# A change to a kernel

A Trainium2 kernel in raw Bass. Each change is traced through the code before it is run; then its result is given, and at the end why.

## The inputs

From the reference program:

~~~python
kernel_name = 'mk_decoder_preln_d1_seqx_r4_814e47'
~~~

The reference program's inputs, by name, type and shape:

~~~text
x: float32 [4, 512, 512]
ctx_2048: float32 [4, 512, 512]
L0_attn_w_qkv: float32 [512, 8192]
L0_attn_w_z: float32 [512, 4096]
L0_attn_w_b: float32 [512, 32]
L0_attn_w_a: float32 [512, 32]
L0_attn_w_out: float32 [4096, 512]
L0_attn_conv_w: float32 [8192, 4]
L0_attn_dt_bias: float32 [32]
L0_attn_A_log: float32 [32]
L0_attn_norm_weight: float32 [128]
L0_xattn_Wh: float32 [4, 128, 128]
L0_xattn_wg_w: float32 [512, 512]
L0_xattn_wo_w: float32 [512, 512]
L0_xattn_gn_gamma: float32 [512]
L0_xattn_gn_beta: float32 [512]
L0_ffn_w_fc: float32 [1280, 512]
L0_ffn_w_proj: float32 [512, 1280]
~~~

## The kernel

This version passes the check below. Parts that the changes do not touch are left out, as marked.

~~~python
from contextlib import ExitStack
import concourse.bass as bass
import numpy as np
from concourse import mybir
P = 128
F32 = mybir.dt.float32
F16 = mybir.dt.float16
BF16 = mybir.dt.bfloat16
I32 = mybir.dt.int32
ALU = mybir.AluOpType
ACT = mybir.ActivationFunctionType
B, S, D = 4, 512, 512
HK, HV, HD = 16, 32, 128
KS = 4
FF = 1280
XH = D // HD
KT = D // P
NT = B * S // P
NC = S // P
G = HK
GV = HV // HK
ROUND = 4
ITERS = G * B
ROUNDS = ITERS // ROUND
# ... lines 25 to 30 stand in the diff
QN = 5
Q_NEGDEC, Q_DEC, Q_BETA, Q_BEND, Q_CDEC = range(QN)
# ... lines 33 to 40 stand in the diff
C_L2 = C_POW + 64
C_RMS = C_L2 + NC
C_KPOW = C_RMS + NC
C_END = C_KPOW + 2 * NC
# ... lines 45 to 47 left out
def shape_constants():
# ... lines 49 to 65 left out
    for h in range(XH):
# ... lines 67 to 69 left out
        rows = np.cumsum(gam ** (-np.arange(S, dtype=np.float64)))
# ... lines 71 to 73 left out
def at(n, per, k):
    q, r = n
    return q * (ROUND * per) + (r * per + k)
def first(n):
    return isinstance(n[0], int) and n[0] * ROUND + n[1] == 0
def back(n, d):
    return n[0], n[1] - d
def wait(eng, sem, value):
    if not isinstance(value, int) or value > 0:
        eng.wait_ge(sem, value)
def chunk(ap, c):
    return ap[:, c * P:(c + 1) * P]
def bc(ap, n, axis=1):
# ... lines 87 to 93 stand in the diff
        xs, xn = sb("x", [P, NT, D]), sb("xn", [P, 4, D])
        stats, mv, veps, rstd = sb("stats", [P, NT, 6]), sb("mv", [P, NT, 2]), sb("veps", [P, NT]), sb("rstd", [P, NT])
        w, dt, al, ea = sb("w", [P, KT, 2 * HV]), sb("dt", [P, HV]), sb("al", [P, HV]), sb("ea", [P, HV])
        pab = sb("pab", [2 * HV, NT * P])
        av, t1, t2, u, g, w1, l1, be, q, eend, eg = (sb(n, [P, NT, HV]) for n in ("a", "t1", "t2", "u", "g", "w1", "l1", "be", "q", "eend", "eg"))
        er = sb("er", [HV, NT, P])
        turn = [ctx.enter_context(nc.psum_tensor(f"h_turn{i}", [P, KT, P], F32)) for i in range(2)]
        pp = [ctx.enter_context(nc.psum_tensor(f"h_pp{i}", [P, NT, HV], F32)) for i in range(2)]
        psab = ctx.enter_context(nc.psum_tensor("h_psab", [P, NT, 2 * HV], F32))
        pss = [ctx.enter_context(nc.psum_tensor(f"h_ps{i}", [P, NT, HV], F32)) for i in range(2)] + [pp[0]]
        PARTS = (0, 1, 2, 4, 8, NT)
# ... lines 105 to 112 left out
        def spread(q_index, b):
            return tabs[:, :, b, q_index * GV * NC:(q_index + 1) * GV * NC].rearrange("p g (h c) -> p g h c", c=NC)
        def gathered(src, b):
            return src[:, b * NC:(b + 1) * NC, :].rearrange("p c (g h) -> p g h c", h=GV)
        @block.sync
        def _(sp):
            for i in range(len(PARTS) - 1):
                src = a["x"][PARTS[i]:PARTS[i + 1]].rearrange("t p n -> p t n")
# ... lines 121 to 127 stand in the diff
            sp.wait_ge(loaded, 64)
        @block.tensor
        def _(pe):
# ... lines 131 to 137 left out
            def project(b):
# ... lines 139 to 150 left out
            def sum_over(i, m):
                nc.tensor.matmul(pss[i][:, :, :], cons[:, m:m + P], g[:, :, :], start=True, stop=True).then_inc(sums, 1)
# ... lines 153 to 173 left out
        def _(pool):
            nc.gpsimd.memset(er[:, :, 0:1], 0.0).then_inc(starts_zeroed, 1)
            pool.wait_ge(cons_loaded, 32)
            for t in range(NT):
# ... lines 178 to 180 left out
                nc.gpsimd.tensor_tensor(rstd[:, t:t + 1], veps[:, t:t + 1], cons[:, C_POW:C_POW + 1], ALU.pow).then_inc(rstd_done, 1)
# ... lines 182 to 236 left out
        def _(act):
            act.dma_start(cons[:, :], a["cons"]).then_inc(cons_loaded, 16)
            act.dma_start(nw[:, :], a["nw"]).then_inc(cons_loaded, 16)
# ... lines 240 to 242 left out
            def take(t):
                act.wait_ge(turned, t + 1)
                nc.scalar.activation(xT[:, :, t * P:(t + 1) * P], turn[t % 2][:, :, :], ACT.Copy).then_inc(taken, 1)
            def take_projected(b):
                act.wait_ge(p_done, b + 1)
                nc.scalar.activation(pab[:, b * S:(b + 1) * S], pp[b % 2][0:2 * HV, :, :], ACT.Copy).then_inc(p_taken, 1)
# ... lines 249 to 258 left out
            nc.scalar.activation(q[:, :, :], psab[:, :, 0:HV], ACT.Exp, scale=-1.0).then_inc(act_chain, 1)
            act.wait_ge(chain, G_STEP)
            nc.scalar.activation(eg[:, :, :], g[:, :, :], ACT.Exp).then_inc(act_chain, 1)
            for b in range(B):
                act.wait_ge(e_turned, b + 1)
                nc.scalar.activation(er[:, b * NC:(b + 1) * NC, 1:P], turn[b % 2][0:HV, :, 1:P], ACT.Copy).then_inc(rows_ready, 1)
            nc.scalar.activation(eend[:, :, :], pss[1][:, :, :], ACT.Exp).then_inc(act_chain, 1)
            act.wait_ge(sums, 2)
            for b in range(B):
                nc.scalar.activation(spread(Q_DEC, b), gathered(pss[0], b), ACT.Exp).then_inc(act_chain, 1)
# ... lines 269 to 275 stand in the diff
        sems = lambda n, k=GV: [sem(f"{n}{i}") for i in range(k)]
        many = lambda n, k, s, d=F32: [sb(f"{n}{i}", s, d) for i in range(k)]
        cb, decay, ident = many("conv", 2, [P, S]), sb("decay", [P, GV, S]), sb("ident", [P, S])
        vraw, vn = sb("vraw", [P, GV, S]), many("vn", 2, [P, NC, GV * NC, 32])
        kf, kn = sb("kf", [P, NC, NC, 32]), many("kn", 2, [P, NC, NC, 32])
        qT, kT = many("qT", 3, [P, S]), many("kT", 3, [P, S])
        tabm = many("tabm", 4, [P, QN * GV * NC])
# ... lines 283 to 288 left out
        dm, em = sb("dm", [P, GV * S], F16), many("em", 2, [P, GV * S], F16)
        zm, zr, imd = many("zm", LEVELS, [P, GV * S], F16), sb("zr", [P, GV * S], F16), sb("imd", [P, GV * S], F16)
        tt = [many(f"tt{i}_", GV, [P, S]) for i in range(2)]
# ... lines 292 to 300 stand in the diff
        tz, te = (ctx.enter_context(nc.psum_tensor(f"d_{n}", [P, S], F32)) for n in ("tz", "te"))
        psa = ctx.enter_context(nc.psum_tensor("d_psa", [P, S], F32))
        psb = ctx.enter_context(nc.psum_tensor("d_psb", [P, S], F32))
        ids_ready, zm_set = sem("ids_ready"), sem("zm_set")
        projected, tap0, taps, silued = (sem(n) for n in ("projected", "tap0", "taps", "silued"))
# ... lines 306 to 309 left out
        q_moved, q_squares, eq_ready = sem("q_moved"), sem("q_squares"), sem("eq_ready")
# ... lines 311 to 316 left out
        s_done, o_done, s_ready, o_ready, o_squares = (sem(n) for n in ("s_done", "o_done", "s_ready", "o_ready", "o_squares"))
        or_ready, o_scaled, gated, o_flipped, stored, kk_copied = (sem(n) for n in ("or_ready", "o_scaled", "gated", "o_flipped", "stored", "kk_copied"))
# ... lines 319 to 322 left out
        def long_slots(eng, slot):
            for u in range(ITERS + 3):
                slot((u // ROUND, u % ROUND), u < ITERS, 1 <= u <= ITERS, 2 <= u <= ITERS + 1, u >= 3)
        def count(n, before=0):
            return at(back(n, before), 1, 1)
        def nth(n, group, k, before=0):
            place = POSITION[group][k]
            if isinstance(place, int):
                return at(back(n, before), len(POSITION[group]), place)
            u = at(back(n, before), 1, 1)
# ... lines 333 to 340 stand in the diff
                return t[:, q * GV * NC:(q + 1) * GV * NC]
            if c is None:
# ... lines 343 to 356 left out
        def packed(bank, l, first=0, size=S):
# ... lines 358 to 376 left out
        TILE = ("k", "q", "v0", "v1", "z0", "z1")
        def bank(name):
            return ring[RING_BANK[name]]
        def conv_of(name):
            return cb[CONV_BUFFER[name]]
        def free(eng, n, name, order, place, freed, lag):
            slot_, v = back(n, -lag[name]), order.index(name)
            for _ in range(3 * len(order)):
# ... lines 385 to 389 left out
                if place[order[v]] == place[name] and (not isinstance(unit[0], int) or 0 <= unit[0] * ROUND + unit[1] < ITERS):
# ... lines 391 to 394 left out
        def _(sp):
# ... lines 396 to 402 stand in the diff
                wait(sp, gam_ready, at(back(n, 1), GV, GV))
# ... lines 404 to 438 stand in the diff
                    if j < 4:
                        sp.wait_ge(projected, nth(n, "projected", j))
# ... lines 441 to 447 stand in the diff
                if left <= 2:
# ... lines 449 to 455 stand in the diff
                    sp.wait_ge(early_loaded, 32)
                    sp.dma_start(xT[:, :, 3 * S:4 * S], wout[:, KT:2 * KT, :]).then_inc(early_loaded, 16)
            def store_v(m):
                sp.wait_ge(v_flipped, at(m, 2, 1))
                wait(sp, v_moved, at(back(m, 1), 80, 80))
                for a in range(NC):
                    sp.dma_start(v_dram[m[1] % 2].rearrange("b i a n -> a i b n")[a],
# ... lines 463 to 469 left out
            def load_k(n):
                sp.wait_ge(k_moved, at(n, 80, 64))
                wait(sp, ks_ready, at(back(n, 2), GV, GV))
                sp.dma_start(kn[n[1] % 2][:, :, :, :].rearrange("p a c j -> p (a c j)"),
                             k_dram[n[1] % 2].rearrange("b i a n -> (b i) (a n)")).then_inc(k_moved, 16)
            def load_v(m):
                sp.wait_ge(v_moved, at(m, 80, 64))
# ... lines 477 to 496 stand in the diff
            slot((ROUNDS, 1), False, False, True, True)
            slot((ROUNDS, 2), False, False, False, True)
            sp.wait_ge(stored, STORES * ITERS)
        @block.gpsimd
        def _(pool):
            nc.gpsimd.tensor_copy(by_chunk(ident), bc(cons[:, C_ID:C_ID + P], NC)).then_inc(ids_ready, 1)
            def table(n):
                q, r = n
                if isinstance(q, int):
                    src = tabs[:, q * (ROUND // B) + r // B, r % B, :]
                else:
                    src = tabs[:, bass.ds(q * (ROUND // B) + r // B, 1), r % B, :].rearrange("p a n -> p (a n)")
                nc.gpsimd.tensor_copy(tabm[r % 4][:, :], src).then_inc(tab_ready, 1)
            def k_norm(n):
                pool.wait_ge(k_squares, at(n, NC, NC))
                nc.gpsimd.tensor_tensor(rkt[:, :], kss[:, :], cons[:, C_L2:C_L2 + NC], ALU.add).then_inc(rk_ready, 1)
# ... lines 513 to 542 left out
            def e_first(n, h):
                e0 = by_chunk(half(em[n[1] % 2], h))
                pool.wait_ge(e0_ready, nth(n, "e0_ready", h))
                nc.gpsimd.tensor_tensor(e0, e0, bc(cons[:, C_ID:C_ID + P], NC), ALU.add).then_inc(e0_ready, 1)
            def q_norm(n):
                pool.wait_ge(q_squares, at(n, NC, NC))
                nc.gpsimd.tensor_tensor(eq[n[1] % 4][:, :], qss[:, :], cons[:, C_RMS:C_RMS + NC], ALU.add).then_inc(eq_ready, 1)
            def b_full(n, h):
# ... lines 551 to 553 left out
                nc.gpsimd.tensor_tensor(bf[h][:, :], kks[:, :], gam[h][:, :], ALU.mult).then_inc(bf_ready, 1)
            def p_full(m, h):
# ... lines 556 to 558 left out
                nc.gpsimd.tensor_tensor(pT[m[1] % 2][h][:, :], kqs[:, :], gamc[m[1] % 2][h][:, :], ALU.mult).then_inc(p_ready, 1)
# ... lines 560 to 571 left out
            def o_norm(s):
                pool.wait_ge(o_squares, at(s, GV * NC, GV * NC))
# ... lines 574 to 585 left out
            def weigh(part):
                w = xT[:, :, (2 + part) * S:(3 + part) * S]
                pool.wait_ge(early_loaded, 32 + 16 * part)
                nc.gpsimd.tensor_tensor(w, w, nw[:, 0:1].unsqueeze(1).to_broadcast([P, KT, S]), ALU.mult).then_inc(early_weighed, 1)
            def slot(n, project, invert, recur, finish):
                m, s, f = back(n, 1), back(n, 2), back(n, 3)
                if n[0] * ROUND + n[1] == ITERS - 1 + 2:
                    weigh(0)
                if recur:
                    p_full(s, 1)
                    p_full(s, 0)
                    i_minus_d(s, 0)
                if invert:
                    b_low(m, 0)
                    e_first(m, 0)
                if project:
                    table(n)
                if recur:
                    decayed_keys(s, 0)
                if invert:
                    e_masked(m, 1)
                if recur:
                    i_minus_d(s, 1)
                if invert:
                    e_first(m, 1)
                if project:
                    gate_beta(n, 1)
                if invert:
                    b_low(m, 1)
                if project:
                    gate_beta(n, 0)
                    gate_strict(n, 1)
                if finish:
                    o_norm(f)
                    o_gate(f, 0)
                    o_gate(f, 1)
                if project:
                    k_norm(n)
                    gate_strict(n, 0)
                    b_full(n, 0)
                if n[0] * ROUND + n[1] == ITERS - 1 + 2:
                    weigh(1)
                if project:
                    b_full(n, 1)
                    e_masked(n, 0)
                if invert:
                    decayed_keys(m, 1)
                if recur:
                    q_norm(s)
            long_slots(pool, slot)
        @block.tensor
        def _(pe):
# ... lines 638 to 709 left out
            def refine(m, h):
                i2, dst = m[1] % 2, (tz, td)[h]
# ... lines 712 to 738 left out
            def solve(s, c):
# ... lines 740 to 746 left out
                for h in range(GV):
                    right = vn[i2][:, :, h * NC, :] if c == 0 else chunk(rr, h)
                    dst = by_block(chunk(psa, h)) if c == 0 else chunk(psa, h)
# ... lines 750 to 768 left out
            def head_start(n, i):
                if n[0] * ROUND + n[1] == ITERS - 1:
# ... lines 771 to 774 left out
                    for piece in range(SPREAD * i // 15, SPREAD * (i + 1) // 15 if i < 15 - 1 else EARLY):
                        if piece == 4 * KT:
                            pe.wait_ge(early_weighed, 2)
                        early_product(nc, acc, xT, piece)
            def slot(n, project, invert, recur, finish):
# ... lines 780 to 869 left out
            long_slots(pe, slot)
        @block.vector
        def _(dve):
            for l in range(LEVELS):
                nc.vector.tensor_copy(zm[l][:, :].rearrange("p (a n) -> p a n", n=P), bc(cons[:, C_ID:C_ID + P], GV * NC)).then_inc(zm_set, 1)
            def convolve(n, j, d):
                c = conv_of(TILE[j])
                if d == 1:
# ... lines 878 to 884 stand in the diff
                    dve.wait_ge(ids_ready, 1)
# ... lines 886 to 888 left out
                nc.vector.tensor_tensor_scan(gam[h][:, :], decay[:, h, :], ident[:, :], 0.0, ALU.mult, ALU.add).then_inc(gam_ready, 1)
            def flip_v(m):
                dve.wait_ge(silued, nth(m, "silued", 2))
                dve.wait_ge(silued, nth(m, "silued", 3))
                wait(dve, v_moved, at(back(m, 1), 80, 64))
# ... lines 894 to 900 stand in the diff
                wait(dve, k_squares, at(back(n, 1), NC, NC))
                nc.vector.transpose(kf[:, :, :, :], kT[third(n)][:, :].rearrange("p (c b j) -> p b c j", c=NC, b=NC)).then_inc(k_flipped, 1)
# ... lines 903 to 909 stand in the diff
                nc.vector.transpose(dm[:, :], em[m[1] % 2][:, :]).then_inc(flipped, 1)
# ... lines 911 to 936 left out
            def copy_kk(n):
# ... lines 938 to 940 left out
                nc.vector.tensor_tensor(by_chunk(kks), by_chunk(bank("kk")), per_token(rk[n[1] % 2][:, 0, :]), ALU.mult).then_inc(kk_copied, 1)
# ... lines 942 to 946 left out
            def slot(n, project, invert, recur, finish):
# ... lines 948 to 1026 left out
            long_slots(dve, slot)
        @block.scalar
        def _(act):
            def first_tap(n, j):
                q, r = n
                if j == 0 and r % B == 0:
# ... lines 1033 to 1039 stand in the diff
                    wait(act, ks_s, at(back(n, 3), 3, 3))
                if j >= 2:
# ... lines 1042 to 1044 left out
                nc.scalar.activation(out, conv_of(TILE[j])[:, :], ACT.Silu).then_inc(silued, 1)
            def z_silu(m, h):
                act.wait_ge(z_projected, nth(m, "z_projected", h))
                wait(act, gated, at(back(m, 2), GV, GV))
                nc.scalar.activation(sz[m[1] % 2][:, 2 * h:2 * h + 2, :], bank(f"z{h}")[:, :].rearrange("p (c n) -> p c n", c=2), ACT.Silu).then_inc(z_silued, 1)
            def squares(src, out, dst, sem_, scale=1.0):
                for c in range(NC):
                    nc.scalar.activation(out(c), src(c), ACT.Square, scale=scale, accum_out=dst[:, c:c + 1]).then_inc(sem_, 1)
# ... lines 1053 to 1057 left out
            def q_square(n):
                act.wait_ge(q_moved, at(n, MOVED, MOVED))
                wait(act, eq_ready, count(n, 1))
                squares(lambda c: qn[:, :, c, :], lambda c: qn[:, :, c, :], qss, q_squares, scale=(RMS_EPS * HD) ** 0.5)
            def scale_v(s):
                act.wait_ge(v_moved, at(s, 80, 80))
                for c in range(NC):
                    v = vn[s[1] % 2][:, :, :, :].rearrange("p a (h c) j -> p (a h) c j", c=NC)[:, :, c, :]
                    nc.scalar.activation(v, v, ACT.Copy, scale=rk[s[1] % 2][:, 1, c:c + 1]).then_inc(v_scaled, 1)
            def b_high(n, h):
                act.wait_ge(bf_ready, nth(n, "bf_ready", h))
                wait(act, refined, nth(n, "refined", h, 2))
                nc.scalar.activation(bh[n[1] % 2][h][:, :], bf[h][:, :], ACT.Copy).then_inc(bh_ready, 1)
            def o_scale(s, h):
                act.wait_ge(or_ready, at(s, 2, 2))
                for c in range(NC):
                    o = oo[s[1] % 2][:, h, c, :]
                    nc.scalar.activation(o, o, ACT.Copy, scale=r2[:, h, c:c + 1]).then_inc(o_scaled, 1)
            def copy_kq(m):
                act.wait_ge(kq_done, count(m))
                wait(act, p_ready, at(back(m, 1), GV, GV))
                for c in range(NC):
                    nc.scalar.activation(chunk(kqs, c), chunk(bank("kq"), c), ACT.Copy, scale=rk[m[1] % 2][:, 0, c:c + 1]).then_inc(kqs_ready, 1)
            def copy_d(m, l):
                act.wait_ge(d_done, at(m, LEVELS, l + 1))
                nc.scalar.activation(even(dm, l), packed(td, l), ACT.Copy).then_inc(d_copied, 1)
            def copy_e(m, l):
                act.wait_ge(e_done, at(m, 2, l - 3))
                act.wait_ge(d_done, at(m, LEVELS, l + 1))
                nc.scalar.activation(odd(em[m[1] % 2], l), packed(te, l), ACT.Copy).then_inc(e_copied, 1)
            def read_q(s, c, h):
                act.wait_ge(qs_s, at(s, 3, c))
                nc.scalar.activation(chunk(oq, h), chunk(psb, h), ACT.Copy, scale=tab(s, Q_DEC, h, c)).then_inc(oq_ready, 1)
            def solved(s, c):
# ... lines 1092 to 1097 left out
                nc.scalar.activation(uu[:, :], psa[:, 0:GV * P], ACT.Copy).then_inc(u_ready, 1)
            def first_state(s):
                act.wait_ge(s_done, at(s, 3, 1))
                nc.scalar.activation(state[:, :], psa[:, 0:GV * P], ACT.Copy).then_inc(first_ready, 1)
            def first_output(s):
                act.wait_ge(o_done, at(s, NC, 1))
                wait(act, o_flipped, count(s, 2))
                nc.scalar.activation(oo[s[1] % 2][:, :, 0, :], psb[:, 0:GV * P].rearrange("p (h d) -> p h d", h=GV), ACT.Copy).then_inc(first_ready, 1)
            def o_square(s, c, h):
                if c == 0:
                    act.wait_ge(first_ready, at(s, 2, 2))
# ... lines 1109 to 1119 stand in the diff
                m, s, f = back(n, 1), back(n, 2), back(n, 3)
                if project:
                    first_tap(n, 0)
                if finish:
# ... lines 1124 to 1149 left out
                if recur:
                    solved(s, 0)
                if finish:
# ... lines 1153 to 1155 left out
                if recur:
                    z_silu(s, 0)
# ... lines 1158 to 1163 stand in the diff
                if project:
# ... lines 1165 to 1172 stand in the diff
                    solved(s, 1)
                    read_q(s, 1, 1)
# ... lines 1175 to 1177 left out
                if project:
# ... lines 1179 to 1191 left out
            long_slots(act, slot)
AREA = 30720
A_W, A_CORE, A_CTX = 0, HV * D, HV * D + 3 * 4 * 4 * P
A_O, A_G, A_V, A_VS, A_AT = 0, 8192, 12288, 16384, 18432
A_WHT = A_CTX + 3 * NT * P
A_Y, A_YT, A_GATE = 16384, 17408, 19456
A_RAW, A_RAWH, A_RAWT, A_WFC, A_WPJ = 8192, A_CTX + 2 * NT * P, 21504, 13824, 8192
# ... lines 1199 to 1205 stand in the diff
def tail(nc, a, cons, nw, xT, acc):
    with ExitStack() as ctx:
        sb = lambda n, s, d=F32: ctx.enter_context(nc.sbuf_tensor(f"t_{n}", s, d))
        sem = lambda n: ctx.enter_context(nc.semaphore(f"t_{n}"))
        sems = lambda n, k: [sem(f"{n}{i}") for i in range(k)]
        x1 = sb("x1", [P, NT, D])
        area = sb("area", [P, AREA])
        xc, wh, m, gb, xn = sb("xc", [P, X_END]), sb("wh", [P, XH, P]), sb("m", [P, XH, P]), sb("gb", [P, 2, KT]), sb("xn", [P, 2, D])
# ... lines 1214 to 1217 left out
        asum, mean, thr, nthr, scale = sb("asum", [P, 3]), sb("mean", [P, 2]), sb("thr", [P, 2]), sb("nthr", [P, 2]), sb("scale", [P, 2])
# ... lines 1219 to 1225 left out
        core = [words(A_CORE + i * 16 * P, 16 * P) for i in range(3)]
# ... lines 1227 to 1251 left out
        w_weighed, w_loaded, core_loaded, x_loaded, c_loaded = sem("w_weighed"), sems("w_loaded", 4), sems("core_loaded", 3), sem("x_loaded"), sem("c_loaded")
# ... lines 1253 to 1259 left out
        hidden, relued, squared, hh_ready, hl_ready, f_done, f_added = (sem(n) for n in ("hidden", "relued", "squared", "hh_ready", "hl_ready", "f_done", "f_added"))
        stored = sems("stored", 2)
        block = ctx.enter_context(nc.Block())
        PARTS = (8, 12, 16, 24, HV)
        CHUNKS = HV // 4
# ... lines 1265 to 1270 left out
        def _(sp):
            def load_core(u):
                q, grp = (u + 2) % CHUNKS, (u + 2) // CHUNKS
                if u >= 3:
                    q3, g3 = (u - 1) % CHUNKS, (u - 1) // CHUNKS
                    if q3 < CHUNKS - 2:
# ... lines 1277 to 1284 stand in the diff
                sp.dma_start(x1[:, b * NC:(b + 1) * NC, :], a["x"][b * NC:(b + 1) * NC].rearrange("t p n -> p t n")).then_inc(x_loaded, 16)
            def load_ctx(h):
                if h:
                    sp.wait_ge(c_loaded, 16 * h)
                sp.dma_start(cT[h], a["ctx"][:, h, :]).then_inc(c_loaded, 16)
# ... lines 1290 to 1314 left out
            for t in range(NT):
                sp.wait_ge(f_added, t + 1)
                sp.dma_start(a["out"][t], res[t % 2]).then_inc(stored[t % 2], 16)
            for i in range(2):
                sp.wait_ge(stored[i], 16 * NT // 2)
        @block.tensor
        def _(pe):
# ... lines 1322 to 1344 left out
            def project_out(grp, t, q, h):
                head = q * 4 + h
                rhs = early_weights(xT, head) if head < 2 * KT else w[:, head, :]
# ... lines 1348 to 1355 stand in the diff
                if grp == 0 and head >= PARTS[0]:
                    pe.wait_ge(w_weighed, head - PARTS[0] + 1)
            def out_chunk(grp, q):
                core_ready(grp * CHUNKS + q - 2)
                for h in range(4):
                    weights_ready(grp, q * 4 + h)
                    for t in range(4):
                        if grp and q == 0 and h == 0:
                            pe.wait_ge(added, (grp - 1) * 4 + t + 1)
# ... lines 1365 to 1385 left out
            def queries(h):
                for b in range(B):
# ... lines 1388 to 1390 left out
                    nc.tensor.matmul(pc[u % 2][:, :], m[:, h, :], xT[:, h, b * S:(b + 1) * S], start=True, stop=True).then_inc(a_done, 1)
# ... lines 1392 to 1401 left out
            def attend(h):
                pe.wait_ge(a_taken, V_AT[h] + B)
                pe.wait_ge(vs_ready, 2 * h + 2)
                for i in range(NC):
# ... lines 1406 to 1408 left out
                    bank = acc[2 + u % 2]
# ... lines 1410 to 1552 left out
        def _(dve):
# ... lines 1554 to 1640 left out
            def finish(b):
# ... lines 1642 to 1704 left out
        def _(act):
# ... lines 1706 to 1737 left out
            def high_part(u):
                act.wait_ge(squared, u + 1)
                nc.scalar.activation(hh[u // HC % 2][:, u % HC, :], h2[u % 2], ACT.Copy).then_inc(hh_ready, 1)
            def rectify(b):
                for k in range(HC):
                    u = b * HC + k
                    act.wait_ge(hidden, u + 1)
                    if u >= 2:
                        act.wait_ge(squared, u - 1)
                    nc.scalar.activation(hr[u % 2], ph[u % 4][:, :], ACT.Relu, scale=H2_DOWN / X_UP ** 2).then_inc(relued, 1)
                    if u:
                        high_part(u - 1)
            def weigh(part):
                act.wait_ge(w_loaded[part], 16)
                for head in range(PARTS[part], PARTS[part + 1]):
                    nc.scalar.activation(w[:, head, :], w[:, head, :], ACT.Copy, scale=nw[:, 0:1]).then_inc(w_weighed, 1)
            for i in range(4):
                if i:
                    act.wait_ge(core_loaded[i - 1], 16)
                act.dma_start(w[:, PARTS[i]:PARTS[i + 1], :], a["wout"][:, PARTS[i]:PARTS[i + 1], :]).then_inc(w_loaded[i], 16)
# ... lines 1758 to 1762 left out
            nc.scalar.activation(whT, turn[0][:, :, :], ACT.Copy).then_inc(m_ready, 1)
            act.wait_ge(m_done, 2)
            nc.scalar.activation(m[:, :, :], turn[1][:, :, :], ACT.Copy).then_inc(m_ready, 1)
# ... lines 1766 to 1804 left out
        def _(pool):
            def deviations(u):
# ... lines 1807 to 1809 left out
                nc.gpsimd.tensor_tensor(rstd[:, u:u + 1], veps[:, u:u + 1], cons[:, C_POW:C_POW + 1], ALU.pow).then_inc(rstd_done, 1)
# ... lines 1811 to 1818 left out
            def o_deviations(c):
                cols = slice(c * B, (c + 1) * B)
                pool.wait_ge(g_mv, (c + 1) * B)
                nc.gpsimd.tensor_scalar(gveps[:, cols], gmv[:, cols, 1], GN_EPS, None, ALU.add).then_inc(g_rstd, 1)
                pool.wait_ge(g_rstd, 2 * c + 1)
                nc.gpsimd.tensor_tensor(grstd[:, cols], gveps[:, cols], cons[:, C_POW:C_POW + B], ALU.pow).then_inc(g_rstd, 1)
# ... lines 1825 to 1835 left out
def decoder_layer(nc, a):
    with ExitStack() as outer:
        cons, nw = (outer.enter_context(nc.sbuf_tensor(n, s, F32)) for n, s in (("cons", [P, C_END]), ("nw", [P, 1])))
        xT = outer.enter_context(nc.sbuf_tensor("xT", [P, KT, NT * P], F32))
# ... lines 1840 to 1849 stand in the diff
    f = lambda n: _np.asarray(i[n])
    pieces = lambda w: w.reshape(w.shape[0] // P, P, -1).transpose(1, 0, 2)
# ... lines 1852 to 1854 left out
    for g in range(G):
        cols = [kdim + g * HD, g * HD] + [2 * kdim + (GV * g + h) * HD for h in range(GV)]
        parts = [qkv[:, :, c:c + HD] for c in cols] + [z[:, :, (GV * g + h) * HD:(GV * g + h + 1) * HD] for h in range(GV)]
        parts = [p.reshape(P, KT * HD) for p in parts] + [cw[c:c + HD] for c in cols]
        groups.append(_np.concatenate(parts, axis=1))
    cons, xcons = shape_constants()
    rows = lambda n, c: _np.ascontiguousarray(_np.broadcast_to(f(n)[None, :], (P, c)))
    ctx = f("ctx_2048").reshape(NT * P, XH, HD).transpose(2, 1, 0)
# ... lines 1863 to 1873 left out
def kernel(**inputs):
    import concourse.bacc as _bacc
    from concourse.bass_utils import run_bass_kernel_spmd as _run
    nc = _bacc.Bacc("TRN2", target_bir_lowering=False, num_devices=1)
# ... lines 1878 to 1886 stand in the diff
    r = _run(nc, [arrays], core_ids=[0])
    return r.results[0]["out"].reshape(B, S, D)
~~~

## The check

Each version is built for the chip and then run in the instruction-level simulator with its race detector on. The run must end, and the outputs must be finite and agree with the reference within bounds. A version can fail by a data race, a semaphore race, a deadlock, NaN or inf, wrong values, a read of memory that it has not written, or a refusal by the build. The simulator fills memory that was never written with NaN and refuses most reads of bytes that still belong to an earlier tile. The race detector takes semaphore waits and drains, with what follows from them, as order. Queue order serves between TensorE's matmuls and transposes, except in the row-tile case below; on another engine it does not order a compute instruction's write after an earlier compute instruction's read, whatever the distance. It also counts as data races, when nothing orders them, two engines on one PSUM bank and 32-partition quadrant, reads included; two matmuls from different row tiles of one tiling mode into one bank and quadrant; and two Pool instructions in which different Q7 cores both read or both write the same 16 partitions, the cores being counted from each operand's start partition. A wait on an engine's compute instruction covers its earlier compute instructions. Most reads of SBUF or PSUM bytes last written under another tensor's name are refused, padding included.

## Change 1, to the kernel above

~~~diff
--- before.py
+++ after.py
@@ -25,6 +25,7 @@
 TILES = 2 + 2 * GV
 WCOLS = TILES * KT * P
 GCOLS = WCOLS + 4 * KS
+TAPS = 4 * KS
 LEVELS = 6
 HALF = P // 2
 RING = 3
@@ -33,8 +34,9 @@
 L2_EPS, RMS_EPS, LN_EPS, GN_EPS = 1e-6, 1e-6, 1e-5, 1e-3
 HC = FF // P
 EARLY, SPREAD = 24, 16
-STORES = 16 * NC * NC
-MOVED = 16 * NC * NC
+STORES = 16 * NC
+MOVED = 16 * (NC + 1)
+SENT = 16 * NC
 C_ID, C_LE, C_GT, C_ONE, C_LT, C_LEV = 0, P, 2 * P, 3 * P, 4 * P, 5 * P
 C_B2T = C_LEV + LEVELS * HALF
 C_POW = C_B2T + P
@@ -87,7 +89,7 @@
     shape = list(ap.shape)
     shape.insert(axis, n)
     return ap.unsqueeze(axis).to_broadcast(shape)
-def head(nc, a, xT, tabs, cons, nw, wc, w_loaded, taps_loaded):
+def head(nc, a, xT, tabs, cons, nw, wc, taps2, w_loaded, taps_loaded):
     with ExitStack() as ctx:
         sb = lambda n, s, d=F32: ctx.enter_context(nc.sbuf_tensor(f"h_{n}", s, d))
         sem = lambda n: ctx.enter_context(nc.semaphore(f"h_{n}"))
@@ -121,7 +123,8 @@
                 sp.dma_start(xs[:, PARTS[i]:PARTS[i + 1], :], src).then_inc(x_loaded[i], 16)
             for j in (1, TILES, 0, 3, 2, 5, 4):
                 cols = slice(j * KT * P, (j + 1) * KT * P) if j < TILES else slice(WCOLS, GCOLS)
-                sp.dma_start(wc[:, cols], a["w"][0, :, cols]).then_inc(w_loaded[j] if j < TILES else taps_loaded, 16)
+                dst = wc[:, cols] if j < TILES else taps2[:, 0, :]
+                sp.dma_start(dst, a["w"][0, :, cols]).then_inc(w_loaded[j] if j < TILES else taps_loaded, 16)
             sp.wait_ge(rows_ready, B)
             sp.wait_ge(starts_zeroed, 1)
             sp.dma_start(a["decay_rows"], er[:, :, :].rearrange("h t i -> h (t i)")).then_inc(loaded, 16)
@@ -269,7 +272,7 @@
             act.wait_ge(sums, 3)
             for b in range(B):
                 nc.scalar.activation(spread(Q_CDEC, b), gathered(pss[2], b), ACT.Exp).then_inc(act_chain, 1)
-def delta_rule(nc, xT, tabs, cons, nw, wc, w_loaded, taps_loaded, acc, early_loaded, early_weighed, decay_dram, w_dram, k_dram, v_dram, core_dram, wout):
+def delta_rule(nc, xT, tabs, cons, nw, wc, taps2, w_loaded, taps_loaded, acc, early_loaded, early_weighed, decay_dram, w_dram, k_dram, q_dram, v_dram, core_dram, wout):
     with ExitStack() as ctx:
         sb = lambda n, s, d=F32: ctx.enter_context(nc.sbuf_tensor(f"d_{n}", s, d))
         sem = lambda n: ctx.enter_context(nc.semaphore(f"d_{n}"))
@@ -292,9 +295,10 @@
         state, rr, uu, oq = sb("state", [P, GV * P]), sb("rr", [P, GV * P]), sb("uu", [P, GV * P]), sb("oq", [P, GV * P])
         vb, ob = sb("vb", [P, NC, GV * NC, 32]), sb("ob", [P, NC, GV * NC, 32])
         oo = many("oo", 2, [P, GV, NC, P])
-        junk, kqs, kks = sb("junk", [P, GV, P], BF16), sb("kqs", [P, S]), sb("kks", [P, S])
+        kqs, kks = sb("kqs", [P, S]), sb("kks", [P, S])
         kss, qss, rkt, rk = sb("kss", [P, NC]), sb("qss", [P, NC]), sb("rkt", [P, NC]), many("rk", 2, [P, 2, NC])
         qf, qn = sb("qf", [P, NC, NC, 32]), sb("qn", [P, NC, NC, 32])
+        squared = qf[:, :, :, :].rearrange("p b c j -> p (b c j)").bitcast(BF16).rearrange("p (n d) -> p n d", d=P)
         eq = many("eq", 4, [P, NC])
         oss, m2, r2 = sb("oss", [P, GV, NC]), sb("m2", [P, GV, NC]), sb("r2", [P, GV, NC])
         ring, td = acc[0:RING], acc[RING]
@@ -333,8 +337,8 @@
             return sum(min(max(u + d, 0), ITERS) for d in place) if u > 0 else 0
         def wtile(j, k):
             return wc[:, (j * KT + k) * P:(j * KT + k + 1) * P]
-        def tap(j, k):
-            return wc[:, WCOLS + j * KS + k:WCOLS + j * KS + k + 1]
+        def tap(n, j, k):
+            return taps2[:, (n[0] * (ROUND // B) + n[1] // B) % 2, j * KS + k:j * KS + k + 1]
         def tab(n, q, h=None, c=None):
             t = tabm[n[1] % 4]
             if h is None:
@@ -396,7 +400,8 @@
             def load_weights(g, j):
                 cols = slice(j * KT * P, (j + 1) * KT * P) if j < TILES else slice(WCOLS, GCOLS)
                 src = w_dram[g, :, cols] if isinstance(g, int) else w_dram[bass.ds(g, 1), :, cols].rearrange("a p n -> (a p) n")
-                sp.dma_start(wc[:, cols], src).then_inc(w_loaded[j] if j < TILES else taps_loaded, 16)
+                dst = wc[:, cols] if j < TILES else taps2[:, g % 2, :]
+                sp.dma_start(dst, src).then_inc(w_loaded[j] if j < TILES else taps_loaded, 16)
             def load_decay(n):
                 g, b = n[0] * (ROUND // B) + n[1] // B, n[1] % B
                 src = decay_dram[g, :, b, :] if isinstance(g, int) else decay_dram[bass.ds(g, 1), :, b, :].rearrange("a h s -> (a h) s")
@@ -404,35 +409,34 @@
                 sp.dma_start(decay[:, :, :], bc(src, P, 0)).then_inc(decay_loaded, 16)
             load_decay((0, 0))
             def slot(n, project, invert, recur, finish):
+                if recur:
+                    store_q(back(n, 2))
+                    load_q(back(n, 2))
                 if invert:
                     next_weights(back(n, 1), 1)
                 if project:
                     next_weights(n, 0)
                 if invert:
                     next_weights(back(n, 1), TILES)
-                if recur:
-                    move_q(back(n, 2))
-                if project:
-                    next_weights(n, 3)
                 if n[0] * ROUND + n[1] < ITERS - 1:
                     load_decay((n[0], n[1] + 1))
                 if project:
                     store_k(n)
                     load_k(n)
+                    next_weights(n, 3)
                 if invert:
                     store_v(back(n, 1))
                 if recur:
                     next_weights(back(n, 2), 4)
-                if recur:
                     next_weights(back(n, 2), 5)
                 if recur:
                     early_load(back(n, 2))
                 if invert:
                     load_v(back(n, 1))
+                if project:
+                    next_weights(n, 2)
                 if finish:
                     store_o(back(n, 3))
-                if project:
-                    next_weights(n, 2)
             def next_weights(n, j):
                 g = n[0] * (ROUND // B) + n[1] // B
                 if n[1] % B == B - 1 and g < G - 1:
@@ -441,7 +445,7 @@
                     elif j < TILES:
                         sp.wait_ge(z_projected, at(n, GV, GV))
                     else:
-                        sp.wait_ge(taps, at(n, 12, 12))
+                        wait(sp, taps, at(back(n, B), 12, 12))
                     load_weights(g + 1, j)
             def early_load(n):
                 left = ITERS - 1 - (n[0] * ROUND + n[1])
@@ -449,7 +453,7 @@
                     sp.wait_ge(z_projected, at(n, GV, GV))
                 if left == 2:
                     sp.wait_ge(stored, STORES * (B * KT))
-                    sp.dma_start(xT[:, :, 0:2 * S], core_dram[0, :, 0:KT, :, :].rearrange("p g c n -> p g (c n)")).then_inc(early_loaded, 16)
+                    sp.dma_start(xT[:, :, 0:2 * S], core_dram[0, :, 0:KT, :, :, :].rearrange("p g q c j -> p g (q c j)")).then_inc(early_loaded, 16)
                 if left == 1:
                     sp.dma_start(xT[:, :, 2 * S:3 * S], wout[:, 0:KT, :]).then_inc(early_loaded, 16)
                 if left == 0:
@@ -477,20 +481,23 @@
                 wait(sp, r_ready, at(back(m, 2), 6, 6))
                 sp.dma_start(vn[m[1] % 2][:, :, :, :].rearrange("p a c j -> p (a c j)"),
                              v_dram[m[1] % 2].rearrange("b i a n -> (b i) (a n)")).then_inc(v_moved, 16)
-            def move_q(m):
+            def store_q(m):
                 sp.wait_ge(v_flipped, at(m, 2, 2))
+                wait(sp, q_moved, at(back(m, 1), MOVED, MOVED))
+                for a in range(NC):
+                    sp.dma_start(q_dram[m[1] % 2].rearrange("b i a n -> a i b n")[a],
+                                 qf[a * 32:(a + 1) * 32].rearrange("p b c j -> p b (c j)")).then_inc(q_moved, 16)
+            def load_q(m):
+                sp.wait_ge(q_moved, at(m, MOVED, SENT))
                 wait(sp, q_squares, at(back(m, 1), NC, NC))
-                for a in range(NC):
-                    for b in range(NC):
-                        sp.dma_start(qn[b * 32:(b + 1) * 32, a].rearrange("p c j -> p (c j)"),
-                                     qf[a * 32:(a + 1) * 32, b].rearrange("p c j -> p (c j)")).then_inc(q_moved, 16)
+                sp.dma_start(qn[:, :, :, :].rearrange("p a c j -> p (a c j)"),
+                             q_dram[m[1] % 2].rearrange("b i a n -> (b i) (a n)")).then_inc(q_moved, 16)
             def store_o(s):
                 g, b = s[0] * (ROUND // B) + s[1] // B, s[1] % B
                 sp.wait_ge(o_flipped, count(s))
-                rows = core_dram[b, :, g, :, :].rearrange("(a i) c (q j) -> q a i c j", i=32, j=32)
+                rows = core_dram[b, :, g, :, :, :].rearrange("(a i) q c j -> q i a (c j)", i=32)
                 for q in range(NC):
-                    for a in range(NC):
-                        sp.dma_start(rows[q, a], ob[q * 32:(q + 1) * 32, a]).then_inc(stored, 16)
+                    sp.dma_start(rows[q], ob[q * 32:(q + 1) * 32].rearrange("p a c j -> p a (c j)")).then_inc(stored, 16)
             for u in range(ITERS):
                 slot((u // ROUND, u % ROUND), True, u >= 1, u >= 2, u >= 3)
             slot((ROUNDS, 0), False, True, True, True)
@@ -878,7 +885,7 @@
                     dve.wait_ge(tap0, nth(n, "tap0", j))
                 else:
                     dve.wait_ge(taps, nth(n, "taps", 3 * j + d - 2))
-                nc.vector.scalar_tensor_tensor(c[:, d:S], bank(TILE[j])[:, 0:S - d], tap(j, KS - 1 - d),
+                nc.vector.scalar_tensor_tensor(c[:, d:S], bank(TILE[j])[:, 0:S - d], tap(n, j, KS - 1 - d),
                                                c[:, d:S], ALU.mult, ALU.add).then_inc(taps, 1)
             def decays(n, h):
                 if first(n):
@@ -894,7 +901,8 @@
                 nc.vector.transpose(vb[:, :, :, :], vraw[:, :, :].rearrange("p h (c b j) -> p b (h c) j", c=NC, b=NC)).then_inc(v_flipped, 1)
             def flip_q(m):
                 dve.wait_ge(silued, nth(m, "silued", 1))
-                wait(dve, q_moved, at(back(m, 1), MOVED, MOVED))
+                wait(dve, o_squares, at(back(m, 2), GV * NC, GV * NC))
+                wait(dve, q_moved, at(back(m, 1), MOVED, SENT))
                 nc.vector.transpose(qf[:, :, :, :], qT[third(m)][:, :].rearrange("p (c b j) -> p b c j", c=NC, b=NC)).then_inc(v_flipped, 1)
             def flip_k(n):
                 dve.wait_ge(silued, nth(n, "silued", 0))
@@ -903,7 +911,6 @@
             def flip_o(s):
                 dve.wait_ge(gated, at(s, GV, GV))
                 wait(dve, stored, at(back(s, 1), STORES, STORES))
-                dve.wait_ge(o_squares, at(s, GV * NC, GV * NC))
                 nc.vector.transpose(ob[:, :, :, :], oo[s[1] % 2][:, :, :, :].rearrange("p h c (a j) -> p a (h c) j", a=NC)).then_inc(o_flipped, 1)
             def flip_e0(m):
                 dve.wait_ge(e0_ready, at(m, 2 * GV, 2 * GV))
@@ -1033,7 +1040,7 @@
                     act.wait_ge(taps_loaded, (q * (ROUND // B) + r // B) * 16 + 16)
                 act.wait_ge(projected, nth(n, "projected", j))
                 free(act, n, TILE[j], CONV_ORDER, CONV_BUFFER, SILUED, CONV_LAG)
-                nc.scalar.activation(conv_of(TILE[j])[:, :], bank(TILE[j])[:, :], ACT.Copy, scale=tap(j, KS - 1)).then_inc(tap0, 1)
+                nc.scalar.activation(conv_of(TILE[j])[:, :], bank(TILE[j])[:, :], ACT.Copy, scale=tap(n, j, KS - 1)).then_inc(tap0, 1)
             def silu(n, j):
                 act.wait_ge(taps, nth(n, "taps", 3 * j + 2))
                 if j == 0:
@@ -1109,11 +1116,9 @@
                     wait(act, or_ready, at(back(s, 1), 2, 1))
                 else:
                     act.wait_ge(o_ready, at(s, NC - 1, c))
-                if (c, h) in ((1, 0), (0, 1)):
-                    out = junk[:, h, :]
-                else:
-                    wait(act, stored, at(back(s, 1), STORES, STORES))
-                    out = ob[:, c, h * NC:(h + 1) * NC, :].rearrange("p b j -> p (b j)")
+                if s[0] * ROUND + s[1] < ITERS - 1:
+                    act.wait_ge(q_moved, at(back(s, -1), MOVED, SENT))
+                out = squared[:, h * NC + c, :]
                 nc.scalar.activation(out, oo[s[1] % 2][:, h, c, :], ACT.Square, scale=HD ** -0.5,
                                      accum_out=oss[:, h, c:c + 1]).then_inc(o_squares, 1)
             def slot(n, project, invert, recur, finish):
@@ -1158,6 +1163,8 @@
                     first_state(s)
                 if invert:
                     copy_d(m, 1)
+                if recur:
+                    first_output(s)
                 if finish:
                     o_scale(f, 0)
                     o_scale(f, 1)
@@ -1165,8 +1172,6 @@
                     k_square(n)
                 if invert:
                     copy_kq(m)
-                if recur:
-                    first_output(s)
                 if invert:
                     copy_d(m, 2)
                 if recur:
@@ -1199,7 +1204,7 @@
 A_X, A_H, A_HH, A_RES = (10752, 11776, 12800, 26624), 16384, (0, 2560, 5120, 18432), 20992
 def early_product(nc, acc, xT, piece):
     head, t = piece // 4, piece % 4
-    core = xT[:, head // GV, (head % GV * NC + t) * P:(head % GV * NC + t + 1) * P]
+    core = xT[:, head // GV, 0:2 * S].rearrange("p (q c j) -> p q c j", q=NC, c=GV * NC)[:, :, head % GV * NC + t, :]
     return nc.tensor.matmul(acc[t][:, :], core, early_weights(xT, head), start=head == 0, stop=False)
 def early_weights(xT, head):
     return xT[:, head % 4, (2 + head // 4) * S:(3 + head // 4) * S]
@@ -1277,8 +1282,8 @@
                         sp.wait_ge(eaten, g3 * (CHUNKS - 2) + q3 - 1)
                     else:
                         sp.wait_ge(summed, 4 * (g3 + 1))
-                src = a["core"][grp, :, 2 * q:2 * q + 2, :, :]
-                sp.dma_start(core[u % 3], src.rearrange("p g c n -> p (g c n)")).then_inc(core_loaded[u % 3], 16)
+                src = a["core"][grp, :, 2 * q:2 * q + 2, :, :, :]
+                sp.dma_start(core[u % 3], src.rearrange("p g q c j -> p (g q c j)")).then_inc(core_loaded[u % 3], 16)
             def load_x(b):
                 if b:
                     sp.wait_ge(x_loaded, 16 * b)
@@ -1348,8 +1353,8 @@
                 return nc.tensor.matmul(acc[t][:, :], core_of(grp, t, q, h), rhs,
                                         start=head == 0, stop=head == HV - 1)
             def core_of(grp, t, q, h):
-                rows = core[(grp * CHUNKS + q - 2) % 3].rearrange("p (g c n) -> p g c n", g=2, c=GV * NC)
-                return rows[:, h // GV, h % GV * NC + t, :]
+                rows = core[(grp * CHUNKS + q - 2) % 3].rearrange("p (g q c j) -> p g q c j", g=2, q=NC, c=GV * NC)
+                return rows[:, h // GV, :, h % GV * NC + t, :]
             def core_ready(u):
                 pe.wait_ge(core_loaded[u % 3], 16 * (u // 3 + 1))
             def weights_ready(grp, head):
@@ -1840,10 +1845,10 @@
         early_loaded, early_weighed = (outer.enter_context(nc.semaphore(n)) for n in ("early_loaded", "early_weighed"))
         w_loaded, taps_loaded = [outer.enter_context(nc.semaphore(f"w_loaded{j}")) for j in range(TILES)], outer.enter_context(nc.semaphore("taps_loaded"))
         with ExitStack() as ctx:
-            tabs, wc = (ctx.enter_context(nc.sbuf_tensor(n, s, F32)) for n, s in (("tabs", [P, G, B, QN * GV * NC]), ("wc", [P, GCOLS])))
-            head(nc, a, xT, tabs, cons, nw, wc, w_loaded, taps_loaded)
+            tabs, wc, taps2 = (ctx.enter_context(nc.sbuf_tensor(n, s, F32)) for n, s in (("tabs", [P, G, B, QN * GV * NC]), ("wc", [P, WCOLS]), ("taps2", [P, 2, TAPS])))
+            head(nc, a, xT, tabs, cons, nw, wc, taps2, w_loaded, taps_loaded)
             acc = [outer.enter_context(nc.psum_tensor(f"acc{i}", [P, S], F32)) for i in range(4)]
-            delta_rule(nc, xT, tabs, cons, nw, wc, w_loaded, taps_loaded, acc, early_loaded, early_weighed, a["decay"], a["w"], a["k_rows"], a["v_rows"], a["core"], a["wout"])
+            delta_rule(nc, xT, tabs, cons, nw, wc, taps2, w_loaded, taps_loaded, acc, early_loaded, early_weighed, a["decay"], a["w"], a["k_rows"], a["q_rows"], a["v_rows"], a["core"], a["wout"])
         tail(nc, a, cons, nw, xT, acc)
 def lay_out(i):
     import numpy as _np
@@ -1878,9 +1883,10 @@
     arrays = lay_out(inputs)
     args = {k[3:]: nc.dram_tensor(k, v.shape, F32, kind="ExternalInput").ap() for k, v in arrays.items()}
     args["out"] = nc.dram_tensor("out", (NT, P, D), F32, kind="ExternalOutput").ap()
-    args["core"] = nc.dram_tensor("core_rows", (B, P, G, GV * NC, P), F32, kind="Internal").ap()
+    args["core"] = nc.dram_tensor("core_rows", (B, P, G, NC, GV * NC, P // NC), F32, kind="Internal").ap()
     decay = nc.dram_tensor("decay_rows", (G, GV, B, S), F32, kind="Internal").ap()
     args["k_rows"] = nc.dram_tensor("k_rows", (2, NC, 32, NC, S // NC), F32, kind="Internal").ap()
+    args["q_rows"] = nc.dram_tensor("q_rows", (2, NC, 32, NC, S // NC), F32, kind="Internal").ap()
     args["v_rows"] = nc.dram_tensor("v_rows", (2, NC, 32, NC, GV * S // NC), F32, kind="Internal").ap()
     args["decay"], args["decay_rows"] = decay, decay.rearrange("g h b s -> (g h) (b s)")
     decoder_layer(nc, args)
~~~

### Trace

1. Hunks in the diff's order.
- Constants: `TAPS = 16`, `STORES = 64`, `MOVED = 80`, `SENT = 64`.
- `head`: the taps load goes to `taps2[:, 0, :]`; `delta_rule` gains `taps2` and `q_dram`.
- `junk` is dropped; `squared` is a BF16 view of `qf`.
- `tap(n, j, k)` selects a half of `taps2`; `load_weights` writes `taps2[:, g % 2, :]`.
- The sync `slot` is reordered, and `move_q` becomes `store_q` and `load_q`.
- The taps reload waits `back(n, B)`; `early_load` and `store_o` use a six-dimensional core.
- `flip_q` gains an `o_squares` wait and waits for SENT; `flip_o` loses its `o_squares` wait.
- `o_square` writes `squared` after a `q_moved` wait; `first_output` moves earlier.
- `early_product`, `load_core` and `core_of` follow the new core layout; allocations follow.

2. DMA counts. `store_o` has one loop of NC=4 DMAs at 16 each, 64 per iteration, equal to `STORES`. `store_q` adds 4*16=64, equal to `SENT`; `load_q` makes 80, equal to `MOVED`. The early load's `STORES * (B * KT)` is 64*16, the first 16 iterations, which are groups 0 to 3. Those are what `0:KT` reads, so the counts agree.

3. Is q moved to the same place? `q_dram` half is [b=4, i=32, a=4, n=128]. `store_q` writes `[a]` as [32, 4, 128] from `qf[a*32:(a+1)*32]` viewed `p b (c j)`, also [32, 4, 128]. `load_q` reads `(b i) (a n)`, giving `qn[b*32+i, a, :] = qf[a*32+i, b, :]`. The removed loops did precisely this. Partitions are taken from dim 0 on the SBUF sides.

4. Are the DRAM halves and `q_moved` ordered? `store_q(m)` waits for 80m, so `load_q(m-1)` and all before it have landed before half m%2 is rewritten. `load_q(m)` waits 80m+64, which only the four stores of m can complete, because `load_q(m)` itself comes later. For m=0 the first wait is at 0 and is skipped. No two sets of increments can meet one threshold. `qn` is protected by `wait(sp, q_squares, at(back(m, 1), NC, NC))`, kept in `load_q`.

5. Taps. Group 0 is written by `head` into half 0 under the `taps2` name; `act.wait_ge(taps_loaded, ...16 + 16)` waits for 16. With iteration 3, the reload of group 1 waits `at((0,-1),12,12)` = 0, skipped, and writes unused half 1. With iteration 7, n=(1,3), it waits 48 and rewrites half 0. Group 0 has 4*12=48 tap increments. Could the count be met with one lagging tile of iteration 3 unread? By then the sync queue has passed `store_v(back(n, 1))` for iterations 4 and 5, whose v flips follow `silued` and hence `taps`; iteration 3 is behind that. The tap0 reads precede their `taps` increments through `dve.wait_ge(tap0, ...)`. For n=(2,-1) the index is 2+(-1)//4=1, the right group. In the last trip `g < G - 1` stops the load.

6. Is `squared` sound in shape? `qf` holds 512 fp32 per partition, so 1024 BF16, seen as 8 rows of 128. Index `h * NC + c` runs 0 to 7. ScalarE may write bf16 to SBUF, and `junk` was BF16 as well.

7. Sharing of `qf` by two uses. Writers are `flip_q(m)` and `o_square(s)`; the reader is `store_q(m)`. `o_square(s)` waits `at(back(s, -1), MOVED, SENT)`, 80(s+1)+64: the stores of q for s+1 have read `qf`. `flip_q(m)` waits for 8(m-1) `o_squares`, all eight of iteration m-2, so `flip_q(s+2)` follows `o_square(s)`. It also waits for the stores of m-1. First trips: m=0 gives -8 and m=1 gives 0, both skipped, rightly. Last trip: s=ITERS-1 has no wait, but ScalarE already waited for the stores of ITERS-1 in `o_square(ITERS-2)`. Is rewriting rows that `o_square(ITERS-2)` wrote ordered by more than the queue? For c=0, `wait(act, or_ready, at(back(s, 1), 2, 1))` comes from `o_norm`, which waits for all eight `o_squares` of s-1. `o_scale(s-1)`, earlier on ScalarE, waits for `or_ready` too, and with that the squares ahead of the first c=0 one are covered as well.

8. Removed waits. `flip_o` waited `o_squares` because `ob` was scratch; ScalarE no longer writes `ob`. `gated` still follows `o_scaled`, which follows `or_ready` and so `o_squares`. The old `stored` wait in `o_square` protected only `ob`; `flip_o` keeps its own `stored` wait.

9. Core layout. `ob` piece q is [32, 4, 8, 32], viewed [32, 4, 256]; `rows[q]` is [i=32, a=4, 256]. So core row a*32+i, at (q, c, j), takes `ob[q*32+i, a, c, j]`, the old element at token q*32+j. `early_load` gives [P, 4, 4*8*32=1024], equal to `0:2*S`. `early_product` takes `[:, :, c, :]`, [P, 4, 32], 128 columns in order q*32+j. `core_of` does likewise from 2*4*8*32=2048 words, equal to `16 * P`. Is a two-step stationary operand legal? Later dims are element steps within the partition, which the Trainium skill's SBUF page allows for operands; the operand is fp32 and no tile position changes.

10. Can the new waits form a cycle? `o_square(s)` on ScalarE, slot s+3, needs `store_q(s+1)`, first in sync slot s+3. That needs all of sync slot s+2, including `store_o(s-1)`; six of the eight old squares already waited for that store. The new parts are `flip_q(s+1)` and, at the last iteration of a group, `projected` of v0. If `flip_q(m)` runs in slot m+1, as its `m` suggests, it precedes the square in pipeline terms: it needs `o_squares(s-1)` and the stores of s, started at the head of sync slot s+2. `store_q` stands before `load_q`, so the stores do not wait for `q_squares(s)`. The positions of `flip_q`, `silu` and the projection of v0 within their slots are in left-out lines, so this stays open.

11. `first_output` moved before `o_scale(f)`, `k_square` and `copy_kq`. It needs `o_done(s, 1)` and `o_flipped` of s-2. The latter belongs to slot s+1. `first_ready` still counts the state first, then the output. Whether TensorE reaches that output without `copy_kq(m)` stands in left-out lines; no printed line makes it depend.

12. Space: `junk` returns 512 bytes, `taps2` takes 128 and `wc` returns 64 per partition. Growth is negative.

13. Weighing. Counts, layouts and buffer reuse close on printed lines. What remains is a possible cycle among ScalarE, the sync queue and the left-out slots, from the new `q_moved` wait or the earlier `first_output`; it would be a deadlock. The riskiest new access, the BF16 square over `qf`, is closed by `act.wait_ge(q_moved, at(back(s, -1), MOVED, SENT))` and the `o_squares` wait in `flip_q`. The forecast is a pass.

Verdict before the run: it passes the check (chance of passing: 77 in 100).

### Result

The version was refused by the build.

~~~text
AssertionError: matmul: the stationary operand (lhsT) lowers to [[8192, 128], [256, 4], [1, 32]], which must be a [K, M] pattern with exactly one free dimension (got 3 dims including the partition dim); slice or rearrange lhsT so its free dims merge (the compiler back end: "RHS AP can only have one free dimension")
  line 329, in long_slots: slot((u // ROUND, u % ROUND), u < ITERS, 1 <= u <= ITERS, 2 <= u <= ITERS + 1, u >= 3)
  line 847, in slot: head_start(s, 0)
  line 785, in head_start: early_product(nc, acc, xT, piece)
  line 1208, in early_product: return nc.tensor.matmul(acc[t][:, :], core, early_weights(xT, head), start=head == 0, stop=False)
~~~

## Trying a fix

The message refuses the stationary operand of `early_product`. Its numbers belong to `core`: 8192 is the partition step of `xT` (KT*NT*P = 4*16*128), followed by 4 pieces q at step 256 and 32 elements j at step 1. Since 32*1 is not 256, q and j cannot merge. Step 9 noticed the two-step operand but wrongly called it legal. The change set this off by storing rows as (q, c, j) and slicing c from the middle. `core_of` makes the same slice in the tail and would be refused next. A repair must give the 128 tokens one step while `store_o` keeps its four DMAs with 256-word runs. The order (q, j, c) does so: token q*32+j lies at 8*(q*32+j)+c. `flip_o` can write that order inside each 256-word block of `ob`; the DMAs remain unchanged.

~~~diff
--- before.py
+++ after.py
@@ -912,5 +912,6 @@
                 dve.wait_ge(gated, at(s, GV, GV))
                 wait(dve, stored, at(back(s, 1), STORES, STORES))
-                nc.vector.transpose(ob[:, :, :, :], oo[s[1] % 2][:, :, :, :].rearrange("p h c (a j) -> p a (h c) j", a=NC)).then_inc(o_flipped, 1)
+                flipped_o = ob[:, :, :, :].rearrange("p a c j -> p a (c j)").rearrange("p a (j c) -> p a c j", c=GV * NC)
+                nc.vector.transpose(flipped_o, oo[s[1] % 2][:, :, :, :].rearrange("p h c (a j) -> p a (h c) j", a=NC)).then_inc(o_flipped, 1)
             def flip_e0(m):
                 dve.wait_ge(e0_ready, at(m, 2 * GV, 2 * GV))
@@ -1205,5 +1206,5 @@
 def early_product(nc, acc, xT, piece):
     head, t = piece // 4, piece % 4
-    core = xT[:, head // GV, 0:2 * S].rearrange("p (q c j) -> p q c j", q=NC, c=GV * NC)[:, :, head % GV * NC + t, :]
+    core = xT[:, head // GV, 0:2 * S].rearrange("p (n c) -> p n c", c=GV * NC)[:, :, head % GV * NC + t]
     return nc.tensor.matmul(acc[t][:, :], core, early_weights(xT, head), start=head == 0, stop=False)
 def early_weights(xT, head):
@@ -1354,6 +1355,6 @@
                                         start=head == 0, stop=head == HV - 1)
             def core_of(grp, t, q, h):
-                rows = core[(grp * CHUNKS + q - 2) % 3].rearrange("p (g q c j) -> p g q c j", g=2, q=NC, c=GV * NC)
-                return rows[:, h // GV, :, h % GV * NC + t, :]
+                rows = core[(grp * CHUNKS + q - 2) % 3].rearrange("p (g n c) -> p g n c", g=2, c=GV * NC)
+                return rows[:, h // GV, :, h % GV * NC + t]
             def core_ready(u):
                 pe.wait_ge(core_loaded[u % 3], 16 * (u // 3 + 1))
~~~

Both operands become 128 elements at step 8, one free dimension, and 8*128 = 1024 words per group still fits. Byte counts, DMA counts and semaphores do not change, because each 256-word block is permuted within itself. The new risk is the transpose's output with inner step 8, which the builder or simulator could reject or order differently. The possible wait cycle left open in step 10 was never reached by the refused build. A pass is more likely than not. Chance of passing: 70 in 100.

The patched version passed the check.

The run confirms the cure in the simulator; the patched version was not run on a chip. Both operands are now 128 elements at step 8, and the transpose's stepped output was accepted and gave right values. The four DMAs of `store_o` and all counts stay. Given up are the operand's unit step and the names: the shapes of `ob` and `core_rows` still read (c, j) where each block holds (j, c).

## Why change 1 failed

For a matmul without `perf_mode=DoubleRow`, the builder allows exactly one free dimension for `lhsT` once its free dims have merged; that requirement comes from the message. Before the change, `early_product` and `core_of` each took 128 words in a row, a single dimension whatever head and tile they named. A constant step between elements is no obstacle; a second step that does not merge with the first is.

On a chip. The build refuses this version, so no program exists and nothing reaches a chip.

The trace in hindsight. Step 9 visited the exact place and closed it wrongly. It asked "Is a two-step stationary operand legal?" and answered from the statement that later dims are element steps within the partition. That statement says where later dims lead, not how many a stationary operand may have. Writing out the steps and counts would have shown that the dims do not merge, while `early_product` before the change sliced `(head % GV * NC + t) * P:(head % GV * NC + t + 1) * P`, one run.

The step's arithmetic on the layout holds, and so do the counts of steps 2, 4 and 5. Step 13 carried the error on: it counted the layouts as closed and named only a possible cycle as remaining.

Step 10 left that cycle open. The patched version keeps the new `q_moved` wait in `o_square`, the order of the sync slot and the earlier `first_output`, and its run ended, so no deadlock arose from them under the check.

To carry over. When a change alters the layout or the slice that a matmul without `perf_mode=DoubleRow` takes as `lhsT`, write out its [step, count] pairs and check that everything after the partition dim merges into a single free dimension, as the message requires.
